# A change to a kernel

A Trainium2 kernel in raw Bass. Each change is traced through the code before it is run; then its result is given, and at the end why.

## The inputs

From the reference program:

~~~python
kernel_name = 'mk_xattn_ffn_d2_seqx_r8_354c93'
~~~

The reference program's inputs, by name, type and shape:

~~~text
x: float32 [8, 256, 128]
ctx_1024: float32 [8, 512, 128]
mask_Bx1x1xS2_ff0: float32 [8, 1, 1, 512]
L0_xattn_wq: float32 [128, 128]
L0_xattn_bq: float32 [128]
L0_xattn_wk: float32 [128, 128]
L0_xattn_bk: float32 [128]
L0_xattn_wv: float32 [128, 128]
L0_xattn_bv: float32 [128]
L0_xattn_wo: float32 [128, 128]
L0_xattn_bo: float32 [128]
L0_ffn_gate_w: float32 [32, 128]
L0_ffn_gate_bias: float32 [32]
L0_ffn_expert_gate: float32 [32, 64, 128]
L0_ffn_expert_up: float32 [32, 64, 128]
L0_ffn_expert_down: float32 [32, 128, 64]
L0_ffn_shared_gate: float32 [128, 128]
L0_ffn_shared_up: float32 [128, 128]
L0_ffn_shared_down: float32 [128, 128]
L1_xattn_Wq: float32 [128, 128]
L1_xattn_bq: float32 [128]
L1_xattn_Wk: float32 [128, 128]
L1_xattn_bk: float32 [128]
L1_xattn_Wv: float32 [128, 128]
L1_xattn_bv: float32 [128]
L1_xattn_Wo: float32 [128, 128]
L1_xattn_bo: float32 [128]
L1_ffn_router_DE: float32 [128, 8]
L1_ffn_w1_eDF: float32 [8, 128, 352]
L1_ffn_w3_eDF: float32 [8, 128, 352]
L1_ffn_w2_eFD: float32 [8, 352, 128]
L1_ffn_ws1_DF: float32 [128, 352]
L1_ffn_ws3_DF: float32 [128, 352]
L1_ffn_ws2_FD: float32 [352, 128]
~~~

## The kernel

This version passes the check below. Parts that the changes do not touch are left out, as marked.

~~~python
import math
from contextlib import ExitStack
import concourse.bass as bass
from concourse import mybir
FP32 = mybir.dt.float32
F32R = mybir.dt.float32r
BF16 = mybir.dt.bfloat16
ALU = mybir.AluOpType
ACT = mybir.ActivationFunctionType
AX = mybir.AxisListType
P = 128
B, SQ, SK, D, H = 8, 256, 512, 128, 16
HD = D // H
PAIRS = H // 2
T = B * SQ
TT = T // P
QT = SQ // P
KC = SK // P
CT = B * KC
EPS = 1e-5
SCALE = 1.0 / math.sqrt(HD)
TERMS = [(0, 0), (0, 1), (1, 0), (0, 2), (2, 0), (1, 1)]
HROWS = HD * len(TERMS)
MASK_ROW = 2 * HROWS
MAX_ROW = MASK_ROW + 3
STACK = MAX_ROW + 3
VC = HD + 1
E0, I0, GROUPS = 32, 64, 4
EP = E0 // 2
E1, F1 = 8, 352
FC = [(0, 128), (128, 128), (256, 96)]
BLK = 512
NB = T // BLK
BIG = 1e30
class Queue:
    def __init__(self, engine, sem):
        self.engine, self.sem, self.count, self.seen = engine, sem, 0, {}
    def after(self, *events):
        for event in events:
            if event is None:
                continue
            if isinstance(event, list):
                self.after(*event)
                continue
            sem, value = event
            if self.seen.get(sem.name, 0) < value:
                self.engine.wait_ge(sem, value)
                self.seen[sem.name] = value
    def run(self, instruction):
        instruction.then_inc(self.sem, 1)
        self.count += 1
        return self.sem, self.count
class Transfers:
    def __init__(self, sem):
        self.sem, self.count = sem, 0
    def start(self, queue, out, in_):
        queue.engine.dma_start(out, in_).then_inc(self.sem, 16)
        self.count += 16
        return self.sem, self.count
def build(nc, A, out):
    stack = ExitStack()
    with stack:
        def sem(name):
            return stack.enter_context(nc.semaphore(name))
        def sbuf(name, shape, dt, scope=stack):
            return scope.enter_context(nc.sbuf_tensor(name, shape, dt))
        pe = Queue(nc.tensor, sem("pe_done"))
        act = Queue(nc.scalar, sem("act_done"))
        dve = Queue(nc.vector, sem("dve_done"))
        pool = Queue(nc.gpsimd, sem("pool_done"))
        sp = Queue(nc.sync, sem("sp_done"))
        engines = (pe, act, dve, pool, sp)
        def transfers(name):
            return Transfers(sem(name))
        x = sbuf("x", [P, TT, D], FP32)
        ident = sbuf("ident", [P, P], FP32)
        ident16 = sbuf("ident16", [P, P], BF16)
        order = sbuf("order", [P, 16 + E1], FP32)
        xT = sbuf("xT", [P, 2, T], F32R)
        stats = sbuf("stats", [P, TT, 6], FP32)
        mv = sbuf("mv", [P, TT, 2], FP32)
        rstd = sbuf("rstd", [P, 3, TT], FP32)
        wnat = sbuf("wnat", [P, 5, D], FP32)
        col = sbuf("col", [P, 4], FP32)
# ... lines 85 to 90 left out
        wscope.close()
        w_nat = sbuf("w_nat", [P, E1 + 1, 2, F1], FP32)
        down1 = sbuf("down1", [P, E1 + 1, 3, D], FP32)
        gscope = ExitStack()
        gu1 = sbuf("gu1", [P, E1 + 1, 2, 2, F1], F32R, gscope)
        gscope.close()
        ctx_nat = sbuf("ctx_nat", [P, SK], FP32)
        kstack = [sbuf(f"kstack{i}", [P, PAIRS, SK], BF16) for i in range(3)]
        qstack = [sbuf(f"qstack{i}", [P, H, SQ], BF16) for i in range(3)]
        scope = ExitStack()
        aw = sbuf("aw", [P, 5, 2, D], F32R, scope)
# ... lines 102 to 109 left out
        rope = sbuf("rope", [P, 2, SK], FP32, scope)
# ... lines 111 to 122 left out
        mparts = sbuf("mparts", [P, 2, QT, 3, H // 2], BF16, scope)
        mT = sbuf("mT", [24, 2, SQ], BF16, scope)
        scope.close()
        ffn = ExitStack()
        route = sbuf("route", [P, 7, TT, E0], FP32, ffn)
        small = sbuf("small", [P, 6, TT, 16], FP32, ffn)
        wparts = sbuf("wparts", [P, TT, 3, E0], BF16, ffn)
        wT = sbuf("wT", [96, T], BF16, ffn)
        rt_nat = sbuf("rt_nat", [P, E0], FP32, ffn)
        rt_w = sbuf("rt_w", [P, 2, E0], F32R, ffn)
        gate_bias = sbuf("gate_bias", [P, E0], FP32, ffn)
        silu = sbuf("silu", [P, 2, BLK], FP32, ffn)
        prod = sbuf("prod", [P, 2, BLK], FP32, ffn)
        hid = sbuf("hid", [P, 3, BLK], FP32, ffn)
        yT = sbuf("yT", [P, BLK], FP32, ffn)
        ffn0 = ExitStack()
        gu0 = sbuf("gu0", [P, EP + 1, 2, 2, D], F32R, ffn0)
        sel0 = sbuf("sel0", [96, EP, P], BF16, ffn0)
        ffn0.close()
        ffn1 = ExitStack()
        sel1 = sbuf("sel1", [96, E1, P], BF16, ffn1)
        gated = sbuf("gated", [P, 2, 2, BLK], F32R, ffn1)
        gatedf = sbuf("gatedf", [P, BLK], FP32, ffn1)
        ffn1.close()
        ffn.close()
        def psum(name, banks):
            return stack.enter_context(nc.psum_tensor(name, [P, 512 * banks], FP32))
        bank = [psum(f"bank{i}", 1)[:, :] for i in range(8)]
        NS, NT = 3, 2
        S0, T0, O, M0, M1 = 0, NS, NS + NT, 6, 7
        free = [None] * 8
        def everybody():
            ends = [(q.sem, q.count) for q in engines if q.count]
            for q in engines:
                q.after(*ends)
        def parts3(hi, whi, wlo, xhi, xlo):
            nc.tensor.matmul(hi, whi, xhi, start=True, stop=False)
            nc.tensor.matmul(hi, whi, xlo, start=False, stop=False)
            return pe.run(nc.tensor.matmul(hi, wlo, xhi, start=False, stop=True))
        def split(src, hi, lo, ready):
            act.after(ready)
            a = act.run(nc.scalar.activation(hi, src, ACT.Copy))
            dve.after(ready, a)
            return dve.run(nc.vector.tensor_tensor(lo, src, hi.bitcast(FP32), ALU.subtract))
        ld_x, ld_const, ld_w = transfers("ld_x"), transfers("ld_const"), transfers("ld_w")
        ld_ctx = [transfers(f"ld_ctx{i}") for i in range(2)]
        x_ready = ld_x.start(sp, x[:, :, :], A["x"])
        ld_const.start(act, ident[:, :], A["c_ident"])
        const_ready = ld_const.start(act, order[:, :], A["c_order"])
        dve.after(const_ready)
        ident_ready = dve.run(nc.vector.tensor_copy(ident16[:, :], ident[:, :]))
        exponent = dve.run(nc.vector.memset(rstd[:, 1, :], -0.5))
        ld_k = [transfers(f"ld_k{i}") for i in range(3)]
        ld_q = [transfers(f"ld_q{i}") for i in range(3)]
        ld_m = [transfers(f"ld_m{i}") for i in range(2)]
        ld_mask, ld_zero = transfers("ld_mask"), transfers("ld_zero")
        ld_ffn, ld_ones = transfers("ld_ffn"), transfers("ld_ones")
        for i in range(3):
            q = dve if i == 0 else pool
            zeros_set = q.run(q.engine.memset(qstack[i][:, :, :].bitcast(FP32)[0:MASK_ROW], 0.0))
            ld_ones.start(act, qstack[i][MASK_ROW:STACK, :, :], A["c_ones"].bitcast(BF16).rearrange("r (h n) -> r h n", h=H))
            ones_set = ld_ones.start(act, kstack[i][MASK_ROW:STACK, :, :], A["c_ones"].bitcast(BF16).rearrange("r (g n) -> r g n", g=PAIRS))
        stacks_set = [(dve.sem, dve.count), zeros_set, ones_set]
        def ln_statistics(tiles, x_done):
            dve.after(x_done)
            for t in tiles:
                e = dve.run(nc.vector.bn_stats(stats[:, t, :], x[:, t, :]))
            dve.after(e)
            for t in tiles:
                e = dve.run(nc.vector.bn_aggr(mv[:, t, :], stats[:, t, :]))
            ts = slice(tiles[0], tiles[-1] + 1)
            dve.after(e)
            e = dve.run(nc.vector.tensor_scalar(rstd[:, 0, ts], mv[:, ts, 1], EPS, None, ALU.add))
            pool.after(e, exponent)
            return pool.run(nc.gpsimd.tensor_tensor(rstd[:, 2, ts], rstd[:, 0, ts], rstd[:, 1, ts], ALU.pow))
        def ln_apply(tiles, slot, ready, xn_read):
            dve.after(ready, xn_read)
            for i, t in enumerate(tiles):
                e = dve.run(nc.vector.tensor_scalar(xn[:, slot + i, :], x[:, t, :], mv[:, t, 0:1],
                                                    rstd[:, 2, t:t + 1], ALU.subtract, ALU.mult))
            return e
        def xattn(layer, x_ready_of):
            pre = f"L{layer}_"
            rope_on = layer == 1
            kinds = 4 if rope_on else 2
            ctx_loaded = ld_ctx[0].start(sp, ctx_nat[:, :], A["ctxT"][:, 0:SK])
# ... lines 209 to 247 left out
            xn_read = [None, None]
            def stack_loads(b, which):
                i = b % 3
                if which == "k":
# ... lines 252 to 266 left out
            def prep_context(b):
                e = ctx_state["loaded"][b]
                act.after(e, ctx_state["kv_read"], aw_ready)
                a = act.run(nc.scalar.activation(ctxT[:, 0, :], ctx_nat[:, :], ACT.Copy))
                yield
                pool.after(e, a, v_set)
                e = ctx_state["split"] = pool.run(nc.gpsimd.tensor_tensor(ctxT[:, 1, :], ctx_nat[:, :], ctxT[:, 0, :].bitcast(FP32), ALU.subtract))
                yield
                if b + 1 < B:
                    sp.after(e)
                    ctx_state["loaded"][b + 1] = ld_ctx[(b + 1) % 2].start(sp, ctx_nat[:, :], A["ctxT"][:, (b + 1) * SK:(b + 2) * SK])
            def prep_ln(b):
                x_ln[b] = ln_statistics([QT * b, QT * b + 1], x_ready_of[b])
                yield
                yield
                e = ln_apply([QT * b, QT * b + 1], 0, x_ln[b], xn_read[0])
                x_ln[b] = e
                pool.after(e, w_ready)
                xs = x[:, QT * b:QT * b + QT, :]
                x_free[b] = pool.run(nc.gpsimd.tensor_tensor(xs, xs, bo[:, :].unsqueeze(1).to_broadcast([P, QT, D]), ALU.add))
                yield
            def prep_k(b):
# ... lines 289 to 302 left out
                else:
# ... lines 304 to 308 left out
                    side.append(k_low_parts(b, r, work[:, 0, :]))
            def k_low_parts(b, ready, rest):
                hi, mid, lo = (kparts[:, i, b % 2, :] for i in range(3))
                yield
                act.after(ready)
                a = act.run(nc.scalar.activation(mid, rest, ACT.Copy))
                yield
                pool.after(a)
                k_parts[b] = work_read[0] = pool.run(nc.gpsimd.tensor_tensor(lo, rest, mid, ALU.subtract))
                yield
                stack_loads(b, "k")
            def k_rotated_parts(b, ready):
                hi, mid, lo = (kparts[:, i, b % 2, :] for i in range(3))
                pool.after(ready)
# ... lines 323 to 392 left out
            def prep(b):
                for job in (prep_context, prep_ln, prep_k, prep_v, prep_x_transpose, prep_q):
                    yield from job(b)
                    yield
            s_count = 0
            def scores_max(b, h, qt):
                nonlocal s_count
                n = S0 + s_count % NS
                s_count += 1
                i = b % 3
                pe.after(k_loaded[b], q_loaded[b], free[n])
                e = pe.run(nc.tensor.matmul(bank[n], qstack[i][0:mask_rows, h, qt * P:(qt + 1) * P],
                                            kstack[i][0:mask_rows, h // 2, :], start=True, stop=True))
                dve.after(e)
                free[n] = dve.run(nc.vector.tensor_reduce(negmax[:, b % 2, h, qt:qt + 1], bank[n], AX.X, ALU.max, negate=True))
                s_last[b, h // 8] = free[n]
# ... lines 409 to 507 left out
            def wait(n):
                for _ in range(n):
                    yield
            def m0_jobs(b):
                if 0 <= b < B:
                    yield
                    yield from max_rows(b, 1)
                else:
                    yield
                if b >= 1:
                    yield from wait(7)
                    yield from out_tile(b - 1, 0)
                    yield
                if b + 1 < B:
                    yield from wait(0 if b >= 1 else 16)
                    while (b + 1, 0) not in mT_event:
                        yield
                    yield
                    yield from max_rows(b + 1, 0)
                    yield
                if b >= 1:
                    yield from out_tile(b - 1, 1)
                    yield
                    yield from next_ln(b - 1)
            def advance(jobs):
                for job in list(jobs):
                    if next(job, "end") == "end":
                        jobs.remove(job)
            jobs = [prep(0)]
            while jobs or side:
                advance(jobs)
                advance(side)
            jobs = [prep(1)]
            units = [(h, qt) for h in range(H) for qt in range(QT)]
            for b in range(-1, B + 1):
                if b >= 0 and b + 2 < B:
                    jobs.append(prep(b + 2))
                jobs.append(m0_jobs(b))
                if b == 0:
                    ffn_loaded = load_ffn_weights(layer)
                for tick in range(32):
                    if b + 1 < B:
                        scores_max(b + 1, *units[tick])
                    if tick == 0 and 0 <= b < B:
                        max_parts(b, 1)
                    if 0 <= b < B:
                        scores_exp(b, tick)
                    if tick % 2:
                        if tick < 8 and b >= 1:
                            values(b - 1, 3, tick // 2)
                        elif tick >= 8 and 0 <= b < B:
                            values(b, tick // 8 - 1, tick % 8 // 2)
                    if tick == 16 and b + 1 < B:
                        max_parts(b + 1, 0)
                    advance(jobs)
                    advance(side)
                while jobs or side:
                    advance(jobs)
                    advance(side)
            return next_ready, ffn_loaded
        def load_ffn_weights(layer):
            if layer == 0:
                ld_ffn.start(sp, e_nat[:, :, :, :], A["L0_gu"])
                return ld_ffn.start(sp, down0[:, :, :], A["L0_down"])
            pre = "L1_ffn_"
            ld_ffn.start(sp, w_nat[:, :, :, :], A["L1_gu"])
            for c, (f0, fn) in enumerate(FC):
                ld_ffn.start(sp, down1[0:fn, 0:E1, c, :], A[pre + "w2_eFD"][:, f0:f0 + fn, :].rearrange("e f d -> f e d"))
                e = ld_ffn.start(sp, down1[0:fn, E1, c, :], A[pre + "ws2_FD"][f0:f0 + fn, :])
            return e
        def cast_parts(ready, columns):
            w, r = route[:, 0, :, 0:columns], route[:, 1, :, 0:columns]
            if columns < E0:
                ready = dve.run(nc.vector.memset(wparts[:, :, :, :], 0.0))
            dve.after(ready)
            e = dve.run(nc.vector.tensor_copy(wparts[:, :, 0, 0:columns], w))
            dve.after(e)
            e = dve.run(nc.vector.tensor_tensor(r, w, wparts[:, :, 0, 0:columns], ALU.subtract))
            dve.after(e)
            e = dve.run(nc.vector.tensor_copy(wparts[:, :, 1, 0:columns], r))
            dve.after(e)
            e = dve.run(nc.vector.tensor_tensor(wparts[:, :, 2, 0:columns], r, wparts[:, :, 1, 0:columns], ALU.subtract))
            for g in range(NB):
                n = 6 + g % 2
                b16 = bank[n].bitcast(BF16)
                pe.after(e, free[n])
                for i in range(4):
                    f = pe.run(nc.tensor.transpose(b16[0:96, i * P:(i + 1) * P],
                                                   wparts[:, 4 * g + i].rearrange("p j h -> p (j h)"), ident16[:, :]))
                act.after(f)
                free[n] = act.run(nc.scalar.activation(wT[:, g * BLK:(g + 1) * BLK], b16[0:96, 0:BLK], ACT.Copy))
            return free[n]
        def router_logits(xT_ready, experts, w_ready):
            pe.after(free[5], w_ready)
            for t in range(TT):
                pe.after(xT_ready[t // QT])
                tok = slice(t * P, (t + 1) * P)
                e = parts3(bank[5][:, t * experts:(t + 1) * experts], xT[:, 0, tok], xT[:, 1, tok],
                           rt_w[:, 0, 0:experts], rt_w[:, 1, 0:experts])
            return e
        class Blocks:
            def __init__(self):
                self.n, self.waiting = 0, None
                self.silu_read, self.prod_read = [None, None], [None, None]
                self.hid_read = [None] * 3
            def unit(self, rows, gu, xhi, xlo, x_ready, weight, down, acc, first, last):
                i, h = self.n % 2, self.n % 3
                self.n += 1
                pe.after(x_ready, free[i])
                g = parts3(bank[i][0:rows, :], gu[0][0], gu[0][1], xhi, xlo)
                pe.after(free[2 + i])
                u = parts3(bank[2 + i][0:rows, :], gu[1][0], gu[1][1], xhi, xlo)
                if weight is not None:
                    pe.after(free[4])
                    w = pe.run(nc.tensor.matmul(bank[4], weight[0], weight[1], start=True, stop=True))
                self.flush()
                act.after(g, self.silu_read[i])
                free[i] = s = act.run(nc.scalar.activation(silu[0:rows, i, :], bank[i][0:rows, :], ACT.Silu))
                dve.after(s, u)
                if weight is not None:
                    dve.after(self.prod_read[i])
                    free[2 + i] = self.silu_read[i] = e = dve.run(nc.vector.tensor_tensor(
                        prod[:, i, :], bank[2 + i], silu[:, i, :], ALU.mult))
                    dve.after(e, w, self.hid_read[h])
                    free[4] = e = self.prod_read[i] = dve.run(nc.vector.tensor_tensor(
                        hid[:, h, :], bank[4], prod[:, i, :], ALU.mult))
                else:
                    dve.after(self.hid_read[h])
                    free[2 + i] = self.silu_read[i] = e = dve.run(nc.vector.tensor_tensor(
                        hid[0:rows, h, :], bank[2 + i][0:rows, :], silu[0:rows, i, :], ALU.mult))
                self.waiting = (rows, h, e, down, acc, first, last)
            def flush(self):
                if self.waiting is None:
                    return
                rows, h, ready, down, acc, first, last = self.waiting
                self.waiting = None
                pe.after(ready)
                if first:
                    pe.after(free[acc])
                self.hid_read[h] = self.done = pe.run(nc.tensor.matmul(bank[acc], down, hid[0:rows, h, :], start=first, stop=last))
            def finish(self, blk, acc, x_free):
                self.flush()
                act.after(self.done, self.y_read)
                free[acc] = e = act.run(nc.scalar.activation(yT[:, :], bank[acc], ACT.Copy))
                pe.after(e, free[5])
                for k in range(4):
                    e = pe.run(nc.tensor.transpose(bank[5][:, k * P:(k + 1) * P], yT[:, k * P:(k + 1) * P], ident[:, :]))
                self.y_read = e
                dve.after(e, x_free)
                xs = x[:, 4 * blk:4 * blk + 4, :].rearrange("p t d -> p (t d)")
                free[5] = dve.run(nc.vector.tensor_tensor(xs, bank[5], xs, ALU.add))
                return free[5]
            y_read = None
        def ffn_0(xT_ready, w_loaded):
            ld_w.start(sp, rt_nat[:, :], A["L0_router"])
            ld_w.start(sp, gate_bias[:, :], A["L0_ffn_gate_bias"].partition_broadcast(P))
# ... lines 664 to 726 left out
            for blk in range(NB):
                cols = slice(blk * BLK, (blk + 1) * BLK)
                acc = 6 + blk % 2
                for u in range(EP + 1):
                    gu = [[gu0[:, u, i, j, :] for j in range(2)] for i in range(2)]
                    weight = (sel0[:, u, :], wT[:, cols]) if u < EP else None
                    blocks.unit(P, gu, xT[:, 0, cols], xT[:, 1, cols], [xT_ready[BLK // SQ * blk + i] for i in range(BLK // SQ)], weight,
                                down0[:, u, :], acc, u == 0, u == EP)
                    if u == 1 and blk:
                        done.append(pending(blocks, blk - 1))
                blocks.flush()
                pending = lambda bl, k, d=blocks.done: finish(bl, k, d, None)
            done.append(pending(blocks, NB - 1))
            return done
        def finish(blocks, blk, done, x_read):
            keep, blocks.done = (blocks.done, blocks.waiting), done
            blocks.waiting = None
            e = blocks.finish(blk, 6 + blk % 2, x_read)
            blocks.done, blocks.waiting = keep
            return e
        def ffn_1(xT_ready, w_loaded):
            ld_w.start(sp, rt_nat[:, 0:E1], A["L1_ffn_router_DE"])
            small_loaded = ld_w.start(sp, sel1[:, :, :], A["c_sel1"].bitcast(BF16))
            rw = split(rt_nat[:, 0:E1], rt_w[:, 0, 0:E1], rt_w[:, 1, 0:E1], small_loaded)
            logits = router_logits(xT_ready, E1, rw)
            act.after(logits)
            scores, eq, sel = (route[:, i, :, 0:E1] for i in range(2, 5))
            free[5] = e = act.run(nc.scalar.activation(scores, bank[5][:, 0:TT * E1].rearrange("p (t e) -> p t e", e=E1), ACT.Copy))
            gate = route[:, 5, :, 0:E1]
            act.after(e)
            e2 = act.run(nc.scalar.activation(gate, scores, ACT.Sigmoid))
            dve.after(e, e2)
            best = small[:, 0, :, 0:1]
            e = dve.run(nc.vector.tensor_reduce(best.rearrange("p t o -> p (t o)"), scores, AX.X, ALU.max))
            dve.after(e)
            e = dve.run(nc.vector.tensor_tensor(eq, scores, best.to_broadcast([P, TT, E1]), ALU.is_equal))
            dve.after(e)
            e = dve.run(nc.vector.tensor_tensor(eq, eq, order[:, 16:16 + E1].unsqueeze(1).to_broadcast([P, TT, E1]), ALU.mult))
            dve.after(e)
            e = dve.run(nc.vector.tensor_reduce(best.rearrange("p t o -> p (t o)"), eq, AX.X, ALU.max))
            dve.after(e)
            e = dve.run(nc.vector.tensor_tensor(sel, eq, best.to_broadcast([P, TT, E1]), ALU.is_equal))
            dve.after(e)
            e = dve.run(nc.vector.tensor_tensor(route[:, 0, :, 0:E1], sel, gate, ALU.mult))
            wT_ready = cast_parts(e, E1)
            for u in range(E1 + 1):
                w_ready = split(w_nat[:, u, :, :], gu1[:, u, :, 0, :], gu1[:, u, :, 1, :], w_loaded)
            blocks = Blocks()
            pe.after(w_loaded, w_ready, wT_ready, small_loaded)
            g_ready, g_read = {}, {}
            order_u = [(blk, u) for blk in range(NB) for u in [E1] + list(range(E1))]
            def gate_inputs(k):
                blk, u = order_u[k]
                if u == E1:
                    return
                cols = slice(blk * BLK, (blk + 1) * BLK)
                pe.after(free[4])
                e = pe.run(nc.tensor.matmul(bank[4], sel1[:, u, :], wT[:, cols], start=True, stop=True))
                dve.after(e, g_read.get("f"))
                full = xfull[:, cols]
                free[4] = e = dve.run(nc.vector.tensor_tensor(gatedf[:, :], bank[4], full, ALU.mult))
                act.after(e, g_read.get(k - 2))
                a = act.run(nc.scalar.activation(gated[:, k % 2, 0, :], gatedf[:, :], ACT.Copy))
                dve.after(a)
                g_ready[k] = g_read["f"] = dve.run(nc.vector.tensor_tensor(
                    gated[:, k % 2, 1, :], gatedf[:, :], gated[:, k % 2, 0, :].bitcast(FP32), ALU.subtract))
            xfull = w_nat[:, :, :, :].rearrange("p a b c -> p (a b c)")[:, 0:T]
            dve.after(w_ready)
            e = dve.run(nc.vector.tensor_tensor(xfull, xT[:, 0, 0:T].bitcast(FP32), xT[:, 1, 0:T].bitcast(FP32), ALU.add))
            dve.after(e)
            done, pending = [], None
            gate_inputs(1)
            for k, (blk, u) in enumerate(order_u):
                cols = slice(blk * BLK, (blk + 1) * BLK)
                acc = 6 + blk % 2
                if u == E1:
                    xs, ready = (xT[:, 0, cols], xT[:, 1, cols]), [xT_ready[BLK // SQ * blk + i] for i in range(BLK // SQ)]
                else:
                    xs, ready = (gated[:, k % 2, 0, :], gated[:, k % 2, 1, :]), g_ready[k]
                for c, (f0, fn) in enumerate(FC):
                    gu = [[gu1[:, u, i, j, f0:f0 + fn] for j in range(2)] for i in range(2)]
                    blocks.unit(fn, gu, xs[0], xs[1], ready, None, down1[0:fn, u, c, :], acc,
                                u == E1 and c == 0, u == E1 - 1 and c == 2)
                    if c == 1 and u == E1 and blk:
                        done.append(pending(blocks, blk - 1))
                g_read[k] = (pe.sem, pe.count)
                if k + 2 < len(order_u):
                    gate_inputs(k + 2)
                if u == E1 - 1:
                    blocks.flush()
                    pending = lambda bl, kk, d=blocks.done: finish(bl, kk, d, None)
            done.append(pending(blocks, NB - 1))
            return done
        xT_ready, w_loaded = xattn(0, [x_ready] * B)
        everybody()
        done = ffn_0(xT_ready, w_loaded)
        everybody()
        xT_ready, w_loaded = xattn(1, [done[b * SQ // BLK] for b in range(B)])
        everybody()
        done = ffn_1(xT_ready, w_loaded)
        st = transfers("store")
        for blk in range(NB):
            sp.after(done[blk])
            stored = st.start(sp, out[:, 4 * blk:4 * blk + 4, :], x[:, 4 * blk:4 * blk + 4, :])
        sp.after(stored)
def constants():
    import numpy as np
    ident = np.eye(P, dtype=np.float32)
    order = np.zeros((P, 16 + E1), np.float32)
    order[:, 0:16] = (np.arange(4)[None, :] < np.arange(4)[:, None]).astype(np.float32).reshape(1, 16)
    order[:, 16:] = E1 - np.arange(E1)
    sel0 = np.zeros((96, EP, P), np.uint16)
    sel1 = np.zeros((96, E1, P), np.uint16)
    for part in range(3):
        for e in range(E0):
            sel0[32 * part + e, e // 2, 64 * (e % 2):64 * (e % 2) + 64] = 0x3F80
        for e in range(E1):
            sel1[32 * part + e, e, :] = 0x3F80
    half = np.arange(0, HD, 2, dtype=np.float32) / np.float32(HD)
    inv = (np.float32(1.0) / np.power(np.float32(10000.0), half)).astype(np.float32)
    angle = (np.arange(SK, dtype=np.float32)[:, None] * inv[None, :]).astype(np.float32)
    rope = np.zeros((P, 2, SK), np.float32)
    for row in range(P):
        d = row % 64 // PAIRS
        a = angle[:, d % (HD // 2)].astype(np.float64)
        rope[row, 0] = np.cos(a)
        rope[row, 1] = np.sin(a) * (-1.0 if d < HD // 2 else 1.0)
    return {"c_ones": np.full((STACK - MASK_ROW, H * SQ), 0x3F80, np.uint16), "c_ident": ident, "c_order": order, "c_sel0": sel0, "c_sel1": sel1, "c_rope": rope}
def laid_out(a):
    import numpy as np
    a = {k: np.asarray(v) for k, v in a.items()}
    def tiles(v):
        return v.reshape(TT, P, D).transpose(1, 0, 2)
    def stacked(w):
        return w.reshape(*w.shape[:-1], PAIRS, 2, HD).swapaxes(-3, -2).swapaxes(-2, -1).reshape(w.shape)
    def half(w):
        return np.roll(w.reshape(*w.shape[:-1], H, HD), HD // 2, axis=-1).reshape(w.shape)
    r = {"x": tiles(a["x"]), "ctxT": a["ctx_1024"].reshape(-1, D).T, "mask": a["mask_Bx1x1xS2_ff0"].reshape(B, SK)}
    for layer, names in ((0, ["wq", "wk", "wv", "wo"]), (1, ["Wq", "Wk", "Wv", "Wo"])):
        pre = f"L{layer}_xattn_"
        wq, wk, wv, wo = (a[pre + n] if layer == 0 else a[pre + n].T for n in names)
        bq, bk = a[pre + "bq"], a[pre + "bk"]
        r[f"L{layer}_w"] = np.stack([stacked(wq), stacked(wk), stacked(half(wq)), stacked(half(wk)), wv], 1)
        r[f"L{layer}_b"] = np.stack([stacked(bq), stacked(bk), stacked(half(bq)), stacked(half(bk))], 1)
        r[f"L{layer}_wo"], r[f"L{layer}_bv"], r[f"L{layer}_bo"] = wo, a[pre + "bv"], a[pre + "bo"]
    pre = "L0_ffn_"
    gu = [np.concatenate([a[pre + "expert_" + n].reshape(EP, P, D), a[pre + "shared_" + n][None]]) for n in ("gate", "up")]
    r["L0_gu"] = np.stack(gu, 1).transpose(3, 0, 1, 2)
    down = a[pre + "expert_down"].transpose(0, 2, 1).reshape(EP, P, D)
    r["L0_down"] = np.concatenate([down, a[pre + "shared_down"].T[None]]).transpose(1, 0, 2)
    r["L0_router"], r[pre + "gate_bias"] = a[pre + "gate_w"].T, a[pre + "gate_bias"]
    pre = "L1_ffn_"
    gu = [np.concatenate([a[pre + f"w{n}_eDF"], a[pre + f"ws{n}_DF"][None]]) for n in (1, 3)]
    r["L1_gu"] = np.stack(gu, 1).transpose(2, 0, 1, 3)
    for n in ("w2_eFD", "ws2_FD", "router_DE"):
        r[pre + n] = a[pre + n]
    return r
def kernel(**inputs):
# ... lines 885 to 889 left out
    for name, value in {**laid_out(inputs), **constants()}.items():
        a = np.ascontiguousarray(value)
        arrays[f"in_{name}"] = a
        aps[name] = nc.dram_tensor(f"in_{name}", a.shape, mybir.dt.from_np(a.dtype), kind="ExternalInput").ap()
    out = nc.dram_tensor("out_x", (P, TT, D), FP32, kind="ExternalOutput").ap()
# ... lines 895 to 898 left out
~~~

## The check

Each version is built for the chip and then run in the instruction-level simulator with its race detector on. The run must end, and the outputs must be finite and agree with the reference within bounds. A version can fail by a data race, a semaphore race, a deadlock, NaN or inf, wrong values, a read of memory that it has not written, or a refusal by the build. The simulator fills memory that was never written with NaN and refuses most reads of bytes that still belong to an earlier tile.

## Change 1, to the kernel above

~~~diff
--- before.py
+++ after.py
@@ -5,6 +5,7 @@
 FP32 = mybir.dt.float32
 F32R = mybir.dt.float32r
 BF16 = mybir.dt.bfloat16
+I32 = mybir.dt.int32
 ALU = mybir.AluOpType
 ACT = mybir.ActivationFunctionType
 AX = mybir.AxisListType
@@ -31,6 +32,8 @@
 FC = [(0, 128), (128, 128), (256, 96)]
 BLK = 512
 NB = T // BLK
+TILES = T // P + E1 - 1
+ORDER = 16 + E1 + TT + E1 * E1 + TILES + TT
 BIG = 1e30
 class Queue:
     def __init__(self, engine, sem):
@@ -57,6 +60,10 @@
         queue.engine.dma_start(out, in_).then_inc(self.sem, 16)
         self.count += 16
         return self.sem, self.count
+    def scatter(self, queue, out, rows, in_):
+        queue.engine.indirect_dma_start(out, bass.IndirectOffsetOnAxis(ap=rows, axis=0), in_, None).then_inc(self.sem, 16)
+        self.count += 16
+        return self.sem, self.count
 def build(nc, A, out):
     stack = ExitStack()
     with stack:
@@ -75,7 +82,8 @@
         x = sbuf("x", [P, TT, D], FP32)
         ident = sbuf("ident", [P, P], FP32)
         ident16 = sbuf("ident16", [P, P], BF16)
-        order = sbuf("order", [P, 16 + E1], FP32)
+        order = sbuf("order", [P, ORDER], FP32)
+        before16 = sbuf("before16", [P, 2, P], BF16)
         xT = sbuf("xT", [P, 2, T], F32R)
         stats = sbuf("stats", [P, TT, 6], FP32)
         mv = sbuf("mv", [P, TT, 2], FP32)
@@ -140,9 +148,14 @@
         sel0 = sbuf("sel0", [96, EP, P], BF16, ffn0)
         ffn0.close()
         ffn1 = ExitStack()
-        sel1 = sbuf("sel1", [96, E1, P], BF16, ffn1)
-        gated = sbuf("gated", [P, 2, 2, BLK], F32R, ffn1)
-        gatedf = sbuf("gatedf", [P, BLK], FP32, ffn1)
+        sel16 = sbuf("sel16", [P, TT, E1], BF16, ffn1)
+        plan = sbuf("plan", [P, 6, 84], FP32, ffn1)
+        row_of = sbuf("row_of", [P, TT], I32, ffn1)
+        expert_of = sbuf("expert_of", [P, TILES], I32, ffn1)
+        token_of = sbuf("token_of", [P, TILES], I32, ffn1)
+        gx = sbuf("gx", [P, TT, D + 1], FP32, ffn1)
+        rows = sbuf("rows", [P, TILES, D + 1], FP32, ffn1)
+        gxT = sbuf("gxT", [P, 2, 2, 4 * P], F32R, ffn1)
         ffn1.close()
         ffn.close()
         def psum(name, banks):
@@ -168,6 +181,7 @@
         ld_ctx = [transfers(f"ld_ctx{i}") for i in range(2)]
         x_ready = ld_x.start(sp, x[:, :, :], A["x"])
         ld_const.start(act, ident[:, :], A["c_ident"])
+        ld_const.start(act, before16[:, :, :], A["c_before"].bitcast(BF16))
         const_ready = ld_const.start(act, order[:, :], A["c_order"])
         dve.after(const_ready)
         ident_ready = dve.run(nc.vector.tensor_copy(ident16[:, :], ident[:, :]))
@@ -182,6 +196,11 @@
             zeros_set = q.run(q.engine.memset(qstack[i][:, :, :].bitcast(FP32)[0:MASK_ROW], 0.0))
             ld_ones.start(act, qstack[i][MASK_ROW:STACK, :, :], A["c_ones"].bitcast(BF16).rearrange("r (h n) -> r h n", h=H))
             ones_set = ld_ones.start(act, kstack[i][MASK_ROW:STACK, :, :], A["c_ones"].bitcast(BF16).rearrange("r (g n) -> r g n", g=PAIRS))
+        rows_in = nc.dram_tensor("rows_in", (TILES * P, D + 1), FP32, kind="Internal").ap()
+        rows_out = nc.dram_tensor("rows_out", (T + TILES * P, D), FP32, kind="Internal").ap()
+        ld_rows = [transfers(f"ld_rows{i}") for i in range(-(-TILES // 4))]
+        ld_back = [transfers(f"ld_back{i}") for i in range(NB)]
+        ld_empty = transfers("ld_empty")
         stacks_set = [(dve.sem, dve.count), zeros_set, ones_set]
         def ln_statistics(tiles, x_done):
             dve.after(x_done)
@@ -545,6 +564,8 @@
                 jobs.append(m0_jobs(b))
                 if b == 0:
                     ffn_loaded = load_ffn_weights(layer)
+                    if layer == 1:
+                        scratch["set"] = ld_empty.start(sp, rows_in, A["c_rows"])
                 for tick in range(32):
                     if b + 1 < B:
                         scores_max(b + 1, *units[tick])
@@ -565,6 +586,7 @@
                     advance(jobs)
                     advance(side)
             return next_ready, ffn_loaded
+        scratch = {}
         def load_ffn_weights(layer):
             if layer == 0:
                 ld_ffn.start(sp, e_nat[:, :, :, :], A["L0_gu"])
@@ -745,77 +767,191 @@
             blocks.done, blocks.waiting = keep
             return e
         def ffn_1(xT_ready, w_loaded):
-            ld_w.start(sp, rt_nat[:, 0:E1], A["L1_ffn_router_DE"])
-            small_loaded = ld_w.start(sp, sel1[:, :, :], A["c_sel1"].bitcast(BF16))
-            rw = split(rt_nat[:, 0:E1], rt_w[:, 0, 0:E1], rt_w[:, 1, 0:E1], small_loaded)
+            rt_loaded = ld_w.start(sp, rt_nat[:, 0:E1], A["L1_ffn_router_DE"])
+            rw = split(rt_nat[:, 0:E1], rt_w[:, 0, 0:E1], rt_w[:, 1, 0:E1], rt_loaded)
             logits = router_logits(xT_ready, E1, rw)
+            def split_weights(u):
+                return split(w_nat[:, u, :, :], gu1[:, u, :, 0, :], gu1[:, u, :, 1, :], w_loaded)
+            shared_ready = split_weights(E1)
             act.after(logits)
             scores, eq, sel = (route[:, i, :, 0:E1] for i in range(2, 5))
-            free[5] = e = act.run(nc.scalar.activation(scores, bank[5][:, 0:TT * E1].rearrange("p (t e) -> p t e", e=E1), ACT.Copy))
-            gate = route[:, 5, :, 0:E1]
+            gates, rank = route[:, 5, :, 0:E1], route[:, 6, :, 0:E1]
+            e = act.run(nc.scalar.activation(scores, bank[5][:, 0:TT * E1].rearrange("p (t e) -> p t e", e=E1), ACT.Copy))
             act.after(e)
-            e2 = act.run(nc.scalar.activation(gate, scores, ACT.Sigmoid))
-            dve.after(e, e2)
-            best = small[:, 0, :, 0:1]
-            e = dve.run(nc.vector.tensor_reduce(best.rearrange("p t o -> p (t o)"), scores, AX.X, ALU.max))
+            free[5] = g = act.run(nc.scalar.activation(gates, scores, ACT.Sigmoid))
+            dve.after(e)
+            best, gate, place = (small[:, i, :, 0:1] for i in range(3))
+            def over_experts(out, in_, op, ready):
+                dve.after(ready)
+                return dve.run(nc.vector.tensor_reduce(out.rearrange("p t o -> p (t o)"), in_, AX.X, op))
+            e = over_experts(best, scores, ALU.max, e)
             dve.after(e)
             e = dve.run(nc.vector.tensor_tensor(eq, scores, best.to_broadcast([P, TT, E1]), ALU.is_equal))
             dve.after(e)
             e = dve.run(nc.vector.tensor_tensor(eq, eq, order[:, 16:16 + E1].unsqueeze(1).to_broadcast([P, TT, E1]), ALU.mult))
-            dve.after(e)
-            e = dve.run(nc.vector.tensor_reduce(best.rearrange("p t o -> p (t o)"), eq, AX.X, ALU.max))
-            dve.after(e)
-            e = dve.run(nc.vector.tensor_tensor(sel, eq, best.to_broadcast([P, TT, E1]), ALU.is_equal))
-            dve.after(e)
-            e = dve.run(nc.vector.tensor_tensor(route[:, 0, :, 0:E1], sel, gate, ALU.mult))
-            wT_ready = cast_parts(e, E1)
-            for u in range(E1 + 1):
-                w_ready = split(w_nat[:, u, :, :], gu1[:, u, :, 0, :], gu1[:, u, :, 1, :], w_loaded)
+            e = over_experts(best, eq, ALU.max, e)
+            dve.after(e)
+            chosen = dve.run(nc.vector.tensor_tensor(sel, eq, best.to_broadcast([P, TT, E1]), ALU.is_equal))
+            dve.after(chosen, g)
+            sel16_ready = dve.run(nc.vector.tensor_copy(sel16[:, :, :], sel))
+            e = dve.run(nc.vector.tensor_tensor(gates, gates, sel, ALU.mult))
+            e = over_experts(gate, gates, ALU.add, e)
+            dve.after(e)
+            gate_ready = dve.run(nc.vector.tensor_tensor(gate.rearrange("p t o -> p (t o)"), gate.rearrange("p t o -> p (t o)"), rstd[:, 2, :], ALU.mult))
             blocks = Blocks()
-            pe.after(w_loaded, w_ready, wT_ready, small_loaded)
-            g_ready, g_read = {}, {}
-            order_u = [(blk, u) for blk in range(NB) for u in [E1] + list(range(E1))]
-            def gate_inputs(k):
-                blk, u = order_u[k]
-                if u == E1:
-                    return
-                cols = slice(blk * BLK, (blk + 1) * BLK)
-                pe.after(free[4])
-                e = pe.run(nc.tensor.matmul(bank[4], sel1[:, u, :], wT[:, cols], start=True, stop=True))
-                dve.after(e, g_read.get("f"))
-                full = xfull[:, cols]
-                free[4] = e = dve.run(nc.vector.tensor_tensor(gatedf[:, :], bank[4], full, ALU.mult))
-                act.after(e, g_read.get(k - 2))
-                a = act.run(nc.scalar.activation(gated[:, k % 2, 0, :], gatedf[:, :], ACT.Copy))
-                dve.after(a)
-                g_ready[k] = g_read["f"] = dve.run(nc.vector.tensor_tensor(
-                    gated[:, k % 2, 1, :], gatedf[:, :], gated[:, k % 2, 0, :].bitcast(FP32), ALU.subtract))
-            xfull = w_nat[:, :, :, :].rearrange("p a b c -> p (a b c)")[:, 0:T]
-            dve.after(w_ready)
-            e = dve.run(nc.vector.tensor_tensor(xfull, xT[:, 0, 0:T].bitcast(FP32), xT[:, 1, 0:T].bitcast(FP32), ALU.add))
-            dve.after(e)
-            done, pending = [], None
-            gate_inputs(1)
-            for k, (blk, u) in enumerate(order_u):
-                cols = slice(blk * BLK, (blk + 1) * BLK)
-                acc = 6 + blk % 2
-                if u == E1:
-                    xs, ready = (xT[:, 0, cols], xT[:, 1, cols]), [xT_ready[BLK // SQ * blk + i] for i in range(BLK // SQ)]
-                else:
-                    xs, ready = (gated[:, k % 2, 0, :], gated[:, k % 2, 1, :]), g_ready[k]
+            pe.after(w_loaded, shared_ready)
+            done, sums = [], {}
+            def shared_units(first, count):
+                for n in range(first, first + count):
+                    blk, c = n // len(FC), n % len(FC)
+                    f0, fn = FC[c]
+                    cols = slice(blk * BLK, (blk + 1) * BLK)
+                    gu = [[gu1[:, E1, i, j, f0:f0 + fn] for j in range(2)] for i in range(2)]
+                    blocks.unit(fn, gu, xT[:, 0, cols], xT[:, 1, cols], [xT_ready[BLK // SQ * blk + i] for i in range(BLK // SQ)],
+                                None, down1[0:fn, E1, c, :], 6 + blk % 2, c == 0, c == len(FC) - 1)
+                    if c == 1 and blk:
+                        done.append(finish(blocks, blk - 1, sums[blk - 1], None))
+                    if c == len(FC) - 1:
+                        blocks.flush()
+                        sums[blk] = blocks.done
+            shared_units(0, 2)
+            ranks = bank[4][:, 0:TT * E1].rearrange("p (t e) -> p t e", e=E1)
+            totals = bank[4][:, TT * E1:(TT + 1) * E1]
+            pe.after(sel16_ready, free[4], const_ready)
+            nc.tensor.matmul(ranks, before16[:, 0, :], sel16[:, :, :], start=True, stop=False)
+            for k in range(1, TT):
+                nc.tensor.matmul(ranks[:, k:TT, :], before16[:, 1, :], sel16[:, 0:TT - k, :], start=False, stop=k == TT - 1)
+            for t in range(TT):
+                e = nc.tensor.matmul(totals, before16[:, 1, :], sel16[:, t, :], start=t == 0, stop=t == TT - 1)
+            counted = pe.run(e)
+            shared_units(2, 1)
+            o = 16 + E1
+            steps = order[:, o:o + TT].unsqueeze(1).to_broadcast([P, E1, TT])
+            before = order[:, o + TT:o + TT + E1 * E1].rearrange("p (a b) -> p a b", b=E1)
+            numbers = order[:, o + TT + E1 * E1:o + TT + E1 * E1 + TILES]
+            tiles_of, first_tile, end_tile = (plan[:, i, 0:E1] for i in range(3))
+            grid = plan[:, 3:5, :].rearrange("p a b -> p (a b)")
+            dve.after(counted)
+            g3 = grid[:, 0:E1 * TT].rearrange("p (e k) -> p e k", k=TT)
+            e = dve.run(nc.vector.tensor_tensor(g3, totals.unsqueeze(2).to_broadcast([P, E1, TT]), steps, ALU.is_gt))
+            dve.after(e)
+            e = dve.run(nc.vector.tensor_reduce(tiles_of, g3, AX.X, ALU.add))
+            dve.after(e)
+            g3 = grid[:, 0:E1 * E1].rearrange("p (a b) -> p a b", b=E1)
+            e = dve.run(nc.vector.tensor_tensor(g3, tiles_of.unsqueeze(1).to_broadcast([P, E1, E1]), before, ALU.mult))
+            dve.after(e)
+            e = dve.run(nc.vector.tensor_reduce(first_tile, g3, AX.X, ALU.add))
+            dve.after(e)
+            free[4] = r = dve.run(nc.vector.scalar_tensor_tensor(rank, first_tile.unsqueeze(1).to_broadcast([P, TT, E1]), float(P), ranks, ALU.mult, ALU.add))
+            e = dve.run(nc.vector.tensor_tensor(end_tile, first_tile, tiles_of, ALU.add))
+            dve.after(r)
+            r = dve.run(nc.vector.tensor_tensor(rank, rank, sel, ALU.mult))
+            r = over_experts(place, rank, ALU.add, r)
+            dve.after(r)
+            placed = dve.run(nc.vector.tensor_copy(row_of[:, :], place.rearrange("p t o -> p (t o)")))
+            e2 = dve.run(nc.vector.tensor_copy(gx[:, :, D], order[:, ORDER - TT:ORDER]))
+            dve.after(gate_ready)
+            sc = transfers("sorted")
+            pool.after(placed, e2, scratch["set"])
+            for t in range(TT):
+                pool.after(dve.run(nc.vector.tensor_scalar(gx[:, t, 0:D], x[:, t, :], mv[:, t, 0:1], small[:, 1, t, 0:1], ALU.subtract, ALU.mult)))
+                sorted_ = sc.scatter(pool, rows_in, row_of[:, t:t + 1], gx[:, t, :])
+                if t == 3:
+                    dve.after(e)
+                    g3 = grid[:, 0:TILES * (E1 - 1)].rearrange("p (j e) -> p j e", e=E1 - 1)
+                    i = dve.run(nc.vector.tensor_tensor(g3, end_tile[:, 0:E1 - 1].unsqueeze(1).to_broadcast([P, TILES, E1 - 1]),
+                                                        numbers.unsqueeze(2).to_broadcast([P, TILES, E1 - 1]), ALU.is_le))
+                    dve.after(i)
+                    i = dve.run(nc.vector.tensor_reduce(plan[:, 5, 0:TILES], g3, AX.X, ALU.add))
+                    dve.after(i)
+                    experts_known = dve.run(nc.vector.tensor_copy(expert_of[:, :], plan[:, 5, 0:TILES]))
+            groups = [range(g, min(g + 4, TILES)) for g in range(0, TILES, 4)]
+            sp.after(sorted_)
+            loaded = []
+            for i, g in enumerate(groups):
+                loaded.append(ld_rows[i].start(sp, rows[:, g[0]:g[-1] + 1, :], rows_in.rearrange("(t p) d -> p t d", p=P)[:, g[0]:g[-1] + 1, :]))
+            for n in range(3, 12):
+                shared_units(n, 1)
+                if n - 3 < E1:
+                    w_ready = split_weights(n - 3)
+            blocks.flush()
+            done.append(finish(blocks, NB - 1, sums[NB - 1], None))
+            turned, numbers_known = {}, {}
+            pe.after(w_ready, experts_known)
+            def turn(i):
+                g = groups[i]
+                n = len(g) * P
+                pe.after(loaded[i], free[4])
+                for k, j in enumerate(g):
+                    e = pe.run(nc.tensor.transpose(bank[4][:, k * P:(k + 1) * P], rows[:, j, 0:D], ident[:, :]))
+                act.after(e, gu_done.get(groups[i - 2][-1]) if i > 1 else None)
+                a = act.run(nc.scalar.activation(gxT[:, i % 2, 0, 0:n], bank[4][:, 0:n], ACT.Copy))
+                dve.after(e, a)
+                free[4] = turned[i] = dve.run(nc.vector.tensor_tensor(gxT[:, i % 2, 1, 0:n], bank[4][:, 0:n], gxT[:, i % 2, 0, 0:n].bitcast(FP32), ALU.subtract))
+                numbers_known[i] = dve.run(nc.vector.tensor_copy(token_of[:, g[0]:g[-1] + 1], rows[:, g[0]:g[-1] + 1, D]))
+            gu_done, hid_ready, hidT_ready, hidT_read, hid_read, expert = {}, {}, {}, {}, {}, {}
+            scattered = transfers("scattered")
+            F = slice(0, F1)
+            def gate_up(j):
+                i, k, m = j // 4, j % 4, j % 2
+                expert[j] = ev = nc.tensor.value_load(expert_of[0:1, j:j + 1], min_val=0, max_val=E1 - 1)
+                pe.after(turned[i])
+                xs = [gxT[:, i % 2, part, k * P:(k + 1) * P] for part in range(2)]
+                for which, n in ((0, m), (1, 2 + m)):
+                    w = [gu1[:, bass.ds(ev, 1), which, part, :].rearrange("p o f -> p (o f)") for part in range(2)]
+                    pe.after(free[n])
+                    e = parts3(bank[n][:, F], xs[0], xs[1], w[0], w[1])
+                    if which == 0:
+                        act.after(e, hid_ready.get(j - 2))
+                        free[n] = s = act.run(nc.scalar.activation(silu[:, m, F], bank[n][:, F], ACT.Silu))
+                gu_done[j] = e
+                dve.after(e, s, hid_read.get(j - 2))
+                free[n] = hid_ready[j] = dve.run(nc.vector.tensor_tensor(prod[:, m, F], bank[n][:, F], silu[:, m, F], ALU.mult))
+            def turn_hidden(j):
+                m = j % 2
+                pe.after(hid_ready[j], free[5])
                 for c, (f0, fn) in enumerate(FC):
-                    gu = [[gu1[:, u, i, j, f0:f0 + fn] for j in range(2)] for i in range(2)]
-                    blocks.unit(fn, gu, xs[0], xs[1], ready, None, down1[0:fn, u, c, :], acc,
-                                u == E1 and c == 0, u == E1 - 1 and c == 2)
-                    if c == 1 and u == E1 and blk:
-                        done.append(pending(blocks, blk - 1))
-                g_read[k] = (pe.sem, pe.count)
-                if k + 2 < len(order_u):
-                    gate_inputs(k + 2)
-                if u == E1 - 1:
-                    blocks.flush()
-                    pending = lambda bl, kk, d=blocks.done: finish(bl, kk, d, None)
-            done.append(pending(blocks, NB - 1))
+                    e = pe.run(nc.tensor.transpose(bank[5][0:fn, c * P:(c + 1) * P], prod[:, m, f0:f0 + fn], ident[:, :]))
+                hid_read[j] = e
+                act.after(e, hidT_read.get(j - 2))
+                a = act.run(nc.scalar.activation(hid[:, m, 0:2 * P], bank[5][:, 0:2 * P], ACT.Copy))
+                dve.after(e, a)
+                d = dve.run(nc.vector.tensor_copy(hid[0:FC[2][1], m, 2 * P:3 * P], bank[5][0:FC[2][1], 2 * P:3 * P]))
+                free[5] = hidT_ready[j] = d
+            def down(j):
+                i, k = j // 4, j % 4
+                n = 6 + i % 2
+                pe.after(hidT_ready[j])
+                if k == 0:
+                    pe.after(free[n])
+                for c, (f0, fn) in enumerate(FC):
+                    w2 = down1[0:fn, bass.ds(expert[j], 1), c, :].rearrange("p o f -> p (o f)")
+                    e = nc.tensor.matmul(bank[n][:, k * P:(k + 1) * P], hid[0:fn, j % 2, c * P:(c + 1) * P], w2, start=c == 0, stop=c == 2)
+                hidT_read[j] = e = pe.run(e)
+                if j == groups[i][-1]:
+                    g = groups[i]
+                    act.after(e, turned[i])
+                    free[n] = a = act.run(nc.scalar.activation(rows[:, g[0]:g[-1] + 1, 0:D], bank[n][:, 0:len(g) * P].rearrange("p (t d) -> p t d", d=P), ACT.Copy))
+                    pool.after(a, numbers_known[i])
+                    for t in g:
+                        back = scattered.scatter(pool, rows_out, token_of[:, t:t + 1], rows[:, t, 0:D])
+                    return back
+            turn(0)
+            for j in range(TILES + 2):
+                if j < TILES:
+                    gate_up(j)
+                if j % 4 == 1 and j // 4 + 1 < len(groups):
+                    turn(j // 4 + 1)
+                if 0 <= j - 1 < TILES:
+                    turn_hidden(j - 1)
+                if j >= 2:
+                    back = down(j - 2) or back if j > 2 else down(0)
+            sp.after(back)
+            for blk in range(NB):
+                ts = slice(4 * blk, 4 * blk + 4)
+                e = ld_back[blk].start(sp, gx[:, ts, 0:D], rows_out.rearrange("(t p) d -> p t d", p=P)[:, ts, :])
+                dve.after(e, done[blk])
+                done[blk] = dve.run(nc.vector.tensor_tensor(x[:, ts, :], gx[:, ts, 0:D], x[:, ts, :], ALU.add))
             return done
         xT_ready, w_loaded = xattn(0, [x_ready] * B)
         everybody()
@@ -832,16 +968,21 @@
 def constants():
     import numpy as np
     ident = np.eye(P, dtype=np.float32)
-    order = np.zeros((P, 16 + E1), np.float32)
-    order[:, 0:16] = (np.arange(4)[None, :] < np.arange(4)[:, None]).astype(np.float32).reshape(1, 16)
-    order[:, 16:] = E1 - np.arange(E1)
+    experts = np.arange(E1)
+    order = [(np.arange(4)[None, :] < np.arange(4)[:, None]).reshape(-1),
+             E1 - experts,
+             P * np.arange(TT),
+             (experts[None, :] < experts[:, None]).reshape(-1),
+             np.arange(TILES)]
+    order = np.concatenate([np.tile(np.concatenate(order), (P, 1)),
+                            np.arange(P)[:, None] + P * np.arange(TT)[None, :]], 1).astype(np.float32)
+    rows = np.zeros((TILES * P, D + 1), np.float32)
+    rows[:, D] = T + np.arange(TILES * P)
+    before = np.stack([np.arange(P)[:, None] < np.arange(P)[None, :], np.ones((P, P), bool)], 1) * np.uint16(0x3F80)
     sel0 = np.zeros((96, EP, P), np.uint16)
-    sel1 = np.zeros((96, E1, P), np.uint16)
     for part in range(3):
         for e in range(E0):
             sel0[32 * part + e, e // 2, 64 * (e % 2):64 * (e % 2) + 64] = 0x3F80
-        for e in range(E1):
-            sel1[32 * part + e, e, :] = 0x3F80
     half = np.arange(0, HD, 2, dtype=np.float32) / np.float32(HD)
     inv = (np.float32(1.0) / np.power(np.float32(10000.0), half)).astype(np.float32)
     angle = (np.arange(SK, dtype=np.float32)[:, None] * inv[None, :]).astype(np.float32)
@@ -851,7 +992,7 @@
         a = angle[:, d % (HD // 2)].astype(np.float64)
         rope[row, 0] = np.cos(a)
         rope[row, 1] = np.sin(a) * (-1.0 if d < HD // 2 else 1.0)
-    return {"c_ones": np.full((STACK - MASK_ROW, H * SQ), 0x3F80, np.uint16), "c_ident": ident, "c_order": order, "c_sel0": sel0, "c_sel1": sel1, "c_rope": rope}
+    return {"c_ones": np.full((STACK - MASK_ROW, H * SQ), 0x3F80, np.uint16), "c_ident": ident, "c_order": order, "c_sel0": sel0, "c_before": before, "c_rows": rows, "c_rope": rope}
 def laid_out(a):
     import numpy as np
     a = {k: np.asarray(v) for k, v in a.items()}
~~~

### Trace

1. The diff, in order.
 - `I32`, `TILES` = 16+7 = 23 and `ORDER` = 16+8+16+64+23+16 = 143 are added.
 - `Transfers.scatter` adds an indirect DMA worth 16.
 - `order` widens and `before16` is new. `sel1`, `gated` and `gatedf` give way to `sel16`, `plan`, `row_of`, `expert_of`, `token_of`, `gx`, `rows` and `gxT`.
 - DRAM `rows_in` [2944,129] and `rows_out` [4992,128] appear, with semaphores `ld_rows` x6, `ld_back` x4 and `ld_empty`.
 - `ld_empty` fills `rows_in` during layer 1 attention.
 - `ffn_1` is rewritten: routing, ranks in bank 4, shared expert, sorted expert tiles, scatter back.
 - The constants change to match.

2. Space. The old ffn1 scope held 2048+8192+2048 = 12288 bytes. The new one holds 256+2016+64+92+92+8256+11868+8192 = 30836. It shares its place with ffn0, which is 34816+4096 = 38912, so the peak there does not move. The persistent growth is 119*4+512 = 988 bytes. The attention scope is partly left out, so the total cannot be formed.

3. Constants. The concatenated row is 16+8+16+64+23 = 127, plus 16 per-partition columns, which is 143. `gx[:, :, D]` copies the last 16, that is p+128t, which is the token number. `c_rows` holds zeros with the unique number 2048+row, so padding goes to 2048..4991, inside `rows_out`.

4. Routing. `scores` is copied by ACT, then `gates` by Sigmoid. `free[5] = g` is the later ACT event and covers the bank 5 read. The DVE waits `dve.after(chosen, g)` before it touches `gates`. Is `rstd[:, 2, :]` valid for the DVE here? It was written by Pool, and `everybody()` puts Pool's count before it. `next_ln` is left out. The printed `ln_apply` computes (x-mean)*rstd, and `gx` computes (x-mean)*(gate*rstd), which matches the removed `xfull*gate` if xT holds that normalized x. `x` is not altered before the `gx` loop: the shared units 0, 1, 2 are all block 0, so `if c == 1 and blk` is false.

5. Ranks. `before16[k,0,m] = k<m` gives the count of earlier partitions, and the k-th ones matmul adds tile t-k to tile t. For k=1 it covers `ranks[:, 1:16]` from `sel16[:, 0:15]`; for k=15 only the last tile. The columns are 128 for ranks and 8 for totals, 136 of 512. Does the totals matmul with `start=t == 0` harm ranks? The Trainium skill says in its PSUM page that such a start clears the written bits of the bank and not the data. Ranks is finished by then, so its data stay. `counted` is on the last matmul, and matmuls complete in program order by the TensorE page.

6. Plan. `tiles_of` counts k with total > 128k, a ceiling. The sum is at most 23, since eight partial tiles add at most seven. `first_tile` sums b<a. `grid` has 168 floats; the uses are 128, 64 and 161. Each reuse follows a reduce that a `dve.after` covers. `scalar_tensor_tensor` has one PSUM input, `ranks`, and the other in SBUF, which is legal. `free[4] = r` is later than the DVE read of totals.

7. Sorting. `place` = 128*first+rank, below 2944, exact in fp32, unique per token. Pool waits `placed, e2, scratch["set"]` and, for each t, the DVE event of `gx[:, t]`. Is the filling DMA ordered before the scatters? Yes, `scratch["set"]` is its full count of 16. The sixteen scatters share `sc`, and `sp.after(sorted_)` waits 256, the whole total, so partial counts cannot satisfy it. Do scatters race with each other in DRAM? Their rows are disjoint by value, so no byte is written twice; whether a detector takes the whole tensor for each is not shown.

8. Expert numbers. At t == 3, `dve.after(e)`: `e` is still the `end_tile` event, as the loop does not reassign it. The count of end_tile[0..6] <= j is 0..7. `pe.after(w_ready, experts_known)` precedes every `value_load`. The weights: `split_weights(n - 3)` runs for n = 3..10, so u = 0..7; `w_ready` is the last DVE event, E1 came earlier, and each subtraction waits for its ACT half. `down1` is covered by `pe.after(w_loaded, shared_ready)`.

9. Shared units 3..11. Unit 4 (c=1, block 1) calls `finish` with `sums[0]`, set at unit 2 after `flush`. `finish` saves and restores `waiting`. Blocks 0..2 finish at units 4, 7, 10, and block 3 after the loop. Their writes to `x` follow the `gx` reads: the DVE first waits for the PE transposes of `yT`, and PE's flush before those waited for a DVE event later than the `gx` reads.

10. `turn`. Groups are five of 4 and one of 3, matching six `ld_rows`. turn(0) precedes the loop; j=1,5,9,13,17 call turn 1..5, and j=21 is refused by the length test. turn(2) overwrites gxT slot 0 after `gu_done[3]`, which gate_up(3) set. ACT and DVE read bank 4 in series through `dve.after(e, a)`.

11. `gate_up`. For j=0 the silu write has no `hid_ready`. Could shared units still be reading silu? ACT waits `e`, PE waited `turned[0]`, a DVE event after all shared units; closed. For j=2, `hid_ready[0]` protects silu and `hid_read[0]` protects prod. Banks 0/1 and 2/3 alternate with `free[n]`. The moving operand is [128,352] F32R.

12. `turn_hidden`. Three transposes fill bank 5 columns 0:384, the last on 96 rows. ACT takes 256 columns and then DVE takes 96 rows, ordered by `a`. `hidT_read[j-2]` guards `hid`; the first writes follow PE events later than the shared flushes. Does `down` read unwritten rows? For c=2 it reads `hid[0:96]`, which was written.

13. `down`. Each k has its own 128 columns and closes its three matmuls before the next start, so cleared bits take nothing. Bank 6+i%2 waits `free[n]` at k == 0. ACT writes `rows[..., 0:D]` after `turned[i]`; token numbers sit in column D, and Pool waits `numbers_known[i]`.

14. Return. `back` is None at j=2..4, is set at j=5, and last at j=24 by down(22), the end of group 5. The last count 368 needs all 23 scatters, so every read of `rows_out` is ordered. All 2048 tokens are present, so no read row is unwritten. `ld_back` overwrites `gx`, whose scatter reads ended before `sorted_` was met by SP. `dve.after(e, done[blk])` then adds.

15. Registers: `value_load` makes 23 values, each live for three trips. The Trainium skill does not say how many an engine holds, and no printed line shows exhaustion.

16. No fault stands. The riskiest access is the read of `rows_out`, closed by `sp.after(back)`; next are the dynamic weight slices, closed by `pe.after(w_ready, experts_known)`. What remains uncertain is register supply and how a detector sees indirect writes. The forecast is a pass.

Verdict before the run: it passes the check (chance of passing: 70 in 100).

### Result

The version passed the check.

## Why change 1 passed

A near version failed with a data race:

~~~text
PsumBankConflict: PSUM bank conflict (core 0): DVE READ(bank5) and the earlier Activation READ(bank5) both use PSUM bank 5, partitions 0-31, and nothing orders them: the earlier instruction is Activation instruction #815 and engine DVE is only synchronized with Activation instructions through #814.
Prior Instruction I-10210 : ACT Activation wait:S[pe_done]>=2112 out=[dt.float32@hid_set:[[1536, 128], [1, 256]]] in=[dt.float32@bank5_set:[[512, 128], [1, 256]], 0, 1, 0] func=ActivationFunctionType.Copy  update:S[act_done]++1
[cut]
~~~

From that version to this one:

~~~diff
--- before.py
+++ after.py
@@ -916,7 +916,7 @@
                 act.after(e, hidT_read.get(j - 2))
                 a = act.run(nc.scalar.activation(hid[:, m, 0:2 * P], bank[5][:, 0:2 * P], ACT.Copy))
-                dve.after(e, hidT_read.get(j - 2))
+                dve.after(e, a)
                 d = dve.run(nc.vector.tensor_copy(hid[0:FC[2][1], m, 2 * P:3 * P], bank[5][0:FC[2][1], 2 * P:3 * P]))
-                free[5] = hidT_ready[j] = [a, d]
+                free[5] = hidT_ready[j] = d
             def down(j):
                 i, k = j // 4, j % 4
~~~

The likeliest break was the shared evacuation of bank 5 in `turn_hidden`. ACT reads columns 0:256 into `hid`, and DVE reads columns 256:384 on 96 rows of the same bank. The columns are disjoint, but the PSUM skill page states that two engines on one bank and 32-partition quadrant at once collide, reads against reads included.

`dve.after(e, a)` makes the DVE copy wait for the ACT copy. Therefore `d` implies `a`, and `free[5] = hidT_ready[j] = d` alone covers both readers for the next transposes and for `down`.

The near version had `dve.after(e, hidT_read.get(j - 2))` there. Both copies then waited only for PE events, the transposes and the earlier `hidT_read`, with no order between them. Its list `[a, d]` protected later users but not the two readers from each other. The message names exactly this: a DVE READ of bank 5 against an Activation READ writing `hid` from 256 columns, with DVE synchronized only through #814 while the read is #815. Message and page agree.

The same pattern in `turn` on bank 4 carries `dve.after(e, a)` too. The scatter and load order also holds: `sp.after(sorted_)` needs 256, and the final `sp.after(back)` needs 368.

The trace in hindsight. The forecast was right. Step 12 decided it: ACT and DVE on bank 5 are "ordered by `a`"; step 10 closed the same pair on bank 4. Step 16 ranked `rows_out` as riskiest, while the near version broke at step 12's place. Step 2 left the attention space total open and step 4 leaned on the left-out `next_ln` for what xT holds. The pass settles, for build and simulator, the space, the register supply of step 15, and step 7's doubt about how a detector sees indirect writes; a chip run is not run.

To carry over. When a change lets ScalarE and VectorE each evacuate part of one PSUM bank, check for a wait between the two reads themselves; disjoint columns and a shared wait on the matmul or transpose do not order them.
